# A change to a kernel

A Trainium2 kernel in raw Bass. Each change is traced through the code before it is run; then its result is given, and at the end why.

## The inputs

The reference program's inputs, by name, type and shape:

~~~text
L0_attn_x: float32 [4, 2048, 512]
L0_attn_W_kv_down: float32 [512, 128]
L0_attn_W_k_up: float32 [128, 512]
L0_attn_W_v_up: float32 [128, 512]
L0_attn_W_q: float32 [512, 512]
L0_attn_W_q_rope: float32 [512, 32]
L0_attn_W_k_rope: float32 [128, 32]
L0_attn_W_o: float32 [512, 512]
L0_ffn_W_r: float32 [512, 512]
L0_ffn_W_k: float32 [512, 512]
L0_ffn_W_v: float32 [512, 512]
L0_ffn_mu_r: float32 [512]
L0_ffn_mu_k: float32 [512]
L0_c: float32 [4, 512]
L0_wmod: float32 [512, 3072]
~~~

## The kernel

This version passes the check below. Parts that the changes do not touch are left out, as marked.

~~~python
from contextlib import ExitStack
import concourse.bass as bass
from concourse import mybir
F32 = mybir.dt.float32
F32R = mybir.dt.float32r
BF16 = mybir.dt.bfloat16
ALU = mybir.AluOpType
ACT = mybir.ActivationFunctionType
AX_X = mybir.AxisListType.X
P = 128
NB, T, D = 4, 2048, 512
NH, HD, DR = 16, 32, 32
DC = 128
CH = 512
NCH = NB * T // CH
TCH = T // CH
NC = D // P
TB = CH // P
GH = P // HD
NG = NH // GH
NU = NG * NB
SCALE = (HD + DR) ** -0.5
# ... lines 23 to 26 left out
def waits(eng, *pairs):
    pairs = [(sem, v if isinstance(v, int) else eng.snap(v)) for sem, v in pairs]
    for sem, v in pairs:
        eng.wait_ge(sem, v)
def wait_alone(eng, sem, value, mark):
    eng.wait_ge(sem, value)
    eng.sem_inc(mark, 1)
def three_pass(mm, out, stat, mov, first=True, last=True):
    mm(out, stat[0], mov[0], start=first, stop=False)
    mm(out, stat[1], mov[0], start=False, stop=False)
    return mm(out, stat[0], mov[1], start=False, stop=last)
def setup(nc, keep, dram, scratch):
    with ExitStack() as ctx:
        sb = lambda n, s, d: ctx.enter_context(nc.sbuf_tensor("mod_" + n, s, d))
        sem = lambda n: ctx.enter_context(nc.semaphore("mod_" + n))
# ... lines 42 to 46 left out
        ps_col = ctx.enter_context(nc.psum_tensor("mod_ps_col", [P, 6 * NC, NB], F32))
        ps_row = ctx.enter_context(nc.psum_tensor("mod_ps_row", [NB, 2, D], F32))
# ... lines 49 to 52 left out
        block = ctx.enter_context(nc.Block())
# ... lines 54 to 62 left out
        def _(act):
            act.wait_ge(c_in, 16 * NC)
            nc.scalar.activation(e_t[:], c_t[:], ACT.Exp, scale=-1.0).then_inc(e_done, 1)
        @block.gpsimd
        def _(pool):
            pool.memset(keep["ident_f"][:], 0.0).then_inc(fill, 1)
            pool.memset(keep["ident_b"][:], 0.0).then_inc(fill, 1)
            pool.memset(keep["mask_kq"][:], 0.0).then_inc(fill, 1)
            pool.memset(keep["mask_qk"][:], 0.0).then_inc(fill, 1)
            pool.wait_ge(fill, 4)
            for name in ("ident_f", "ident_b"):
                pool.affine_select(out=keep[name][:], in_=keep[name][:], compare_op=ALU.not_equal, fill=1.0,
                                   base=0, pattern=[[-1, P]], channel_multiplier=1).then_inc(filled, 1)
            pool.affine_select(out=keep["mask_kq"][:], in_=keep["mask_kq"][:], compare_op=ALU.is_ge, fill=MASKED,
                               base=0, pattern=[[1, P]], channel_multiplier=-1).then_inc(filled, 1)
            pool.affine_select(out=keep["mask_qk"][:], in_=keep["mask_qk"][:], compare_op=ALU.is_ge, fill=MASKED,
                               base=0, pattern=[[-1, P]], channel_multiplier=1).then_inc(filled, 1)
        @block.vector
        def _(dve):
# ... lines 82 to 86 left out
            dve.memset(keep["minus_half"][:], -0.5)
            dve.memset(keep["ones32"][:], 1.0)
            link(dve.memset(keep["carry_flag"][:], 1.0))
            for n in range(0, NCH, TCH):
                dve.memset(keep["carry_flag"][:, n:n + 1], 0.0)
            dve.wait_ge(e_done, 1)
            link(dve.tensor_scalar(e_t[:], e_t[:], 1.0, None, ALU.add))
            link(dve.reciprocal(e_t[:], e_t[:]))
            dve.tensor_tensor(s_t[:], c_t[:], e_t[:], ALU.mult).then_inc(s_ready, 1)
            dve.wait_ge(col_ready, 1)
            for part, (idx, plus) in enumerate(((0, 0.0), (1, 1.0), (3, 0.0), (4, 1.0))):
                for b in range(NB):
                    dve.tensor_scalar(keep["mod"][:, part, :, b * TCH:(b + 1) * TCH],
                                      ps_col[:, idx * NC:(idx + 1) * NC, b:b + 1].broadcast_to([P, NC, TCH]),
                                      plus, None, ALU.add)
            dve.wait_ge(row_ready, 1)
            link(dve.tensor_copy(graw[:], ps_row[:]))
            link(dve.scalar_tensor_tensor(out=gabs[:], in0=graw[:], scalar=-1.0, in1=graw[:], op0=ALU.mult, op1=ALU.max))
            link(dve.tensor_scalar(graw[:], graw[:], 0.0, 2.0, ALU.is_ge, ALU.mult))
            link(dve.tensor_scalar(graw[:], graw[:], -1.0, None, ALU.add))
            dve.scalar_tensor_tensor(out=gate[:], in0=gabs[:], scalar=0.25, in1=graw[:],
                                     op0=ALU.max, op1=ALU.mult).then_inc(gate_ready, 1)
        @block.tensor
        def _(pe):
            pe.wait_ge(w_in, 16)
            pe.wait_ge(s_ready, 1)
            for i in range(6 * NC):
                for c in range(NC):
                    mm = pe.matmul(ps_col[:, i, :], wmod[:, c, i * P:(i + 1) * P], s_t[:, c, :],
                                   start=(c == 0), stop=(c == NC - 1))
            mm.then_inc(col_ready, 1)
            for j, part in enumerate((2, 5)):
                for c in range(NC):
                    mm = pe.matmul(ps_row[:, j, :], s_t[:, c, :], wmod[:, c, part * D:(part + 1) * D],
                                   start=(c == 0), stop=(c == NC - 1))
            mm.then_inc(row_ready, 1)
def projection(nc, keep, dram, scratch):
    with ExitStack() as ctx:
        sb = lambda n, s, d: ctx.enter_context(nc.sbuf_tensor("prj_" + n, s, d))
        sem = lambda n: ctx.enter_context(nc.semaphore("prj_" + n))
# ... lines 127 to 149 left out
        ps_t = ctx.enter_context(nc.psum_tensor("prj_ps_t", [P, NC, CH], F32))
        ps = ctx.enter_context(nc.psum_tensor("prj_ps_proj", [P, 4, CH], F32))
# ... lines 152 to 162 left out
        IDX = {g: i for i, g in enumerate(GRP)}
        USES = [len(range(s, NGRP, 4)) for s in range(4)]
        HI = {g: i + 1 for i, g in enumerate(["c", "q0", "q1", "q2", "q3", "k0", "k1", "k2", "k3"])}
# ... lines 166 to 174 left out
        sp_mark, dve_mark, pool_mark = sem("sp_mark"), sem("dve_mark"), sem("pool_mark")
        block = ctx.enter_context(nc.Block())
        @block.sync
        def _(sp):
# ... lines 179 to 198 left out
            def body(n, load_x, load_tab):
                if load_x:
                    wait_alone(sp, xn_ready, TB * (n + 1) + TB, sp_mark)
                    sp.dma_start(x_sb[:], x_v[n + 2]).then_inc(x_in, 16)
                wait_alone(sp, hi_ready, len(HI) * n + HI["q3"], sp_mark)
                sp.dma_start(to["q_hi"][n], as_f32(q[0][:])).then_inc(st_q, 16)
                wait_alone(sp, *was_taken("q3", n), sp_mark)
                wait_alone(sp, *was_taken("q2", n), sp_mark)
                wait_alone(sp, *was_taken("q1", n), sp_mark)
                wait_alone(sp, *was_taken("q0", n), sp_mark)
                sp.dma_start(to["q_lo"][n], as_f32(q[1][:])).then_inc(st_q, 16)
                wait_alone(sp, rot_hi, 2 * n + 2, sp_mark)
# ... lines 211 to 214 left out
                wait_alone(sp, rot_lo, 2 * n + 2, sp_mark)
                for j in range(2):
                    sp.dma_start(to_r[1][j][n], as_f32(rot[1][:, j, None, :]).broadcast_to([DR, NG, CH])).then_inc(st_r, 16)
                wait_alone(sp, hi_ready, len(HI) * n + HI["k3"], sp_mark)
                sp.dma_start(to["k_hi"][n], as_f32(k[0][:])).then_inc(st_k, 16)
                for g in ("k3", "k2", "k1", "k0"):
                    wait_alone(sp, *was_taken(g, n), sp_mark)
                sp.dma_start(to["k_lo"][n], as_f32(k[1][:])).then_inc(st_k, 16)
                for g in ("v0", "v1", "v2", "v3"):
                    wait_alone(sp, *was_taken(g, n), sp_mark)
# ... lines 225 to 232 left out
        def _(dve):
            for t in taken:
                dve.sem_inc(t, 1)
            dve.wait_ge(w_in, 16 * 10)
            for i, (raw, (hi, lo)) in enumerate(weights):
                dve.wait_ge(w_hi, i + 1)
                dve.tensor_tensor(lo[:], raw[:], as_f32(hi[:]), ALU.subtract).then_inc(w_lo, 1)
            def layernorm(n):
# ... lines 241 to 247 left out
                dve.tensor_scalar(veps[:], mv[:, :, 1], EPS, None, ALU.add).then_inc(veps_done, 1)
            def normalise(n, reuse):
                dve.wait_ge(rstd_done, n + 1)
                if reuse:
                    dve.wait_ge(t_ready, NC * n)
                for m in range(TB):
                    dve.tensor_scalar(xn[:, m, :], x_sb[:, m, :], mv[:, m, 0:1], rstd[:, m:m + 1],
                                      ALU.subtract, ALU.mult).then_inc(xn_ready, 1)
            def modulate(n, reuse):
                for c in range(NC):
# ... lines 258 to 260 left out
                    dve.tensor_scalar(h_f[:, c, :], ps_t[:, c, :], keep["mod"][:, 1, c, bass.ds(n, 1)],
                                      keep["mod"][:, 0, c, bass.ds(n, 1)], ALU.mult, ALU.add).then_inc(hf_ready, 1)
            def rotate(g, j, n, reuse):
# ... lines 264 to 267 left out
                dve.tensor_tensor(rot_a[:, j, :], ps[0:DR, b, :], rot_tab[0:DR, :], ALU.mult).then_inc(rot_mul, 1)
                dve.tensor_tensor(rot_b[:, j, :], ps[DR:2 * DR, b, :], rot_tab[DR:2 * DR, :], ALU.mult).then_inc(taken[b], 1)
# ... lines 270 to 273 left out
                dve.tensor_tensor(rot_f[:, j, :], rot_a[:, j, :], rot_b[:, j, :], ALU.add).then_inc(rot_sum, 1)
# ... lines 275 to 280 left out
            def body(n, nxt, reuse):
                rotate("qr", 0, n, reuse)
                low_part("c", ckv[1][:], ckv[0][:], n, None, 0)
                if nxt:
                    layernorm(n + 1)
                low_part("q0", q[1][:, 0, :], q[0][:, 0, :], n, st_q, 32)
                if nxt:
                    normalise(n + 1, True)
                for g in range(1, 3):
                    low_part(f"q{g}", q[1][:, g, :], q[0][:, g, :], n, st_q, 32)
                if nxt:
# ... lines 292 to 297 left out
            normalise(0, False)
# ... lines 299 to 304 left out
        def _(act):
            for s in (st_q, st_k, st_v, st_r):
                act.sem_inc(s, 1)
# ... lines 308 to 325 left out
            def body(n, nxt):
# ... lines 327 to 330 left out
                if nxt:
# ... lines 332 to 345 left out
        def _(pool):
            def inv_std(n):
                pool.wait_ge(veps_done, n + 1)
                pool.tensor_tensor(rstd[:], veps[:], keep["minus_half"][:], ALU.pow).then_inc(rstd_done, 1)
# ... lines 350 to 356 left out
            def body(n, nxt):
                low_rotary(0, n)
                if nxt:
# ... lines 360 to 368 left out
        def _(pe):
            mm = pe.matmul
            def transposes(n, reuse):
# ... lines 372 to 374 left out
                for c in range(NC):
                    for m in range(TB):
                        last = pe.transpose(ps_t[:, c, m * P:(m + 1) * P], xn[:, m, c * P:(c + 1) * P], keep["ident_f"][:])
                    last.then_inc(t_ready, 1)
            def over_channels(g, w, lo_col, width, n):
                pe.wait_ge(*bank_free(g, n))
                for c in range(NC):
                    last = three_pass(mm, ps[0:width, IDX[g] % 4, :],
                                      [a[:, c, lo_col:lo_col + width] for a in w], [a[:, c, :] for a in h],
                                      first=(c == 0), last=(c == NC - 1))
                last.then_inc(grp_ready, 1)
            def from_latent(g, stat, mov, width, n):
                pe.wait_ge(*bank_free(g, n))
                three_pass(mm, ps[0:width, IDX[g] % 4, :], stat, mov).then_inc(grp_ready, 1)
            def body(n, nxt):
# ... lines 390 to 394 left out
                if nxt:
                    transposes(n + 1, True)
                over_channels("q3", w_q, 3 * P, P, n)
                pe.wait_ge(*was_taken("c", n))
                from_latent("kr", [a[:] for a in w_kr], [a[:] for a in ckv], 2 * DR, n)
                for g in range(NG):
                    from_latent(f"k{g}", [a[:, 0, g * P:(g + 1) * P] for a in w_up], [a[:] for a in ckv], P, n)
                for m in range(TB):
                    from_latent(f"v{m}", [a[:, m * P:(m + 1) * P] for a in ckv], [a[:, 1, :] for a in w_up], P, n)
            pe.wait_ge(w_lo, len(weights))
            transposes(0, False)
            with pe.Fori(0, NCH - 1) as n:
                body(n, True)
            body(NCH - 1, False)
STEPS = [TB * (j + 1) for j in range(TCH)]
# ... lines 410 to 442 stand in the diff
        sb = lambda n, s, d: ctx.enter_context(nc.sbuf_tensor("att_" + n, s, d))
        sem = lambda n: ctx.enter_context(nc.semaphore("att_" + n))
        k_a = sb("k_a", [P, GH, T], F32R)
        k_b = sb("k_b", [2 * HD + 1, GH, T], F32R)
        q_a = [sb(f"q_a{j}", [P, GH, CH], F32R) for j in range(TCH)]
# ... lines 448 to 460 stand in the diff
        v_in = [sem(f"v_in{j}") for j in range(TCH)]
        m_in = [sem(f"m_in{j}") for j in range(TCH)]
        scores_ready = sem("scores_ready")
        probs_ready = sem("probs_ready")
        pv_done = sem("pv_done")
# ... lines 466 to 471 stand in the diff
        max_ready = sem("max_ready")
        ones_ready = sem("ones_ready")
        PLAN = max_schedule()
# ... lines 475 to 504 stand in the diff
            return NPIECE * (u - 1 if j < 2 else u) + NAHEAD + ORDER.index((j, "turn")) + 1
        sp_mark, dve_mark, pool_mark = sem("sp_mark"), sem("dve_mark"), sem("pool_mark")
        block = ctx.enter_context(nc.Block())
        @block.sync
        def _(sp):
            heads = {a: scratch[a].rearrange("n (h r) t -> n r h t", h=GH) for a in ("q_hi", "q_lo", "k_hi", "k_lo")}
            def rotary(a, i):
                return scratch[a][i][:, None, :].broadcast_to([DR, GH, CH])
            def load_q(u, j):
                i = TCH * u + j
                for row, src in ((0, heads["q_hi"][i]), (HD, rotary("qr_hi", i)),
                                 (2 * HD, heads["q_hi"][i]), (3 * HD, rotary("qr_hi", i))):
                    sp.dma_start(as_f32(q_a[j][row:row + HD, :, :]), src).then_inc(q_in[j], 16)
                for row, src in ((0, heads["q_lo"][i]), (HD, rotary("qr_lo", i))):
                    sp.dma_start(as_f32(q_b[j][row:row + HD, :, :]), src).then_inc(q_in[j], 16)
            def load_k(u, j):
                i = TCH * u + j
                for row, src in ((0, heads["k_hi"][i]), (HD, rotary("kr_hi", i)),
                                 (2 * HD, heads["k_lo"][i]), (3 * HD, rotary("kr_lo", i))):
                    sp.dma_start(as_f32(k_a[row:row + HD, :, j * CH:(j + 1) * CH]), src).then_inc(k_in[j], 16)
                for row, src in ((0, heads["k_hi"][i]), (HD, rotary("kr_hi", i))):
                    sp.dma_start(as_f32(k_b[row:row + HD, :, j * CH:(j + 1) * CH]), src).then_inc(k_in[j], 16)
            def load_v(u, j):
                sp.dma_start(v[:, j, :, :], scratch["v"][TCH * u + j]).then_inc(v_in[j], 16)
            def place_max(u, j):
                wait_alone(sp, piece_taken, turned(u, j), sp_mark)
                sp.dma_start(as_f32(q_b[j][2 * HD:2 * HD + 1, :, :]).rearrange("o h (r t) -> o (h r) t", t=P),
                             as_f32(neg_max[:, j, :])).then_inc(m_in[j], 16)
            def store_o(u, j):
                wait_alone(sp, o_ready, TCH * u + j + 2, sp_mark)
                sp.dma_start(scratch["o"][TCH * u + j], o_sb[:]).then_inc(o_stored, 16)
            def body(u, nxt):
                for j in range(TCH - 1):
# ... lines 538 to 549 stand in the diff
                        if j == 1:
                            place_max(u + 1, 0)
                    load_q(u + 1, TCH - 1)
                store_o(u, TCH - 1)
                if nxt:
                    place_max(u + 1, 1)
            for j in range(TCH):
                load_k(0, j)
                load_q(0, j)
                load_v(0, j)
            place_max(0, 0)
            place_max(0, 1)
            with sp.Fori(0, NU - 1) as u:
                body(u, True)
            body(NU - 1, False)
# ... lines 565 to 582 stand in the diff
                act.wait_ge(o_ready, TCH * u + j + 1)
                act.copy(o_raw[:], ps_o[:]).then_inc(o_copied, 1)
            def body(u):
                for j in range(TCH):
                    for i in range(STEPS[j]):
                        exponentials(u, j, i)
                        if i == 0 and j:
                            take_output(u, j - 1)
                take_output(u, TCH - 1)
            with act.Fori(0, NU) as u:
                body(u)
        @block.vector
# ... lines 595 to 601 stand in the diff
                    j, seq, bank = item[0], NPIECE * u + place + n, (place + n) % MBANKS
                    dve.wait_ge(piece_ready, seq + 1)
                    if item[1] == "turn":
# ... lines 605 to 615 stand in the diff
                                      ALU.max).then_inc(piece_taken, 1)
# ... lines 617 to 643 stand in the diff
                        place += len(part)
                        if n < len(extra):
                            extra[n]()
            maxima(0, AHEAD, 0)
            with dve.Fori(0, NU - 1) as u:
                body(u, True)
# ... lines 650 to 670 stand in the diff
        def _(pe):
            mm = pe.matmul
            pe.sem_inc(pv_done, RING)
            pe.wait_ge(ones_ready, 1)
# ... lines 675 to 693 stand in the diff
                    if kc == 0:
                        pe.wait_ge(q_in[j], loads(u))
                    pe.wait_ge(k_in[kc], loads(u))
                width = CH if kc < j else (r + 1) * P
                last = mm(ps_m[:, bank, 0:width], q_a[j][:, hh, r * P:(r + 1) * P], k_a[:, hh, kc * CH:kc * CH + width],
                          start=True, stop=(kc < j))
                if kc == j:
# ... lines 701 to 740 stand in the diff
                    parts = [lambda hh=hh: scores(u, j, i, hh) for hh in range(GH) if s < NSTEP]
                    if before:
                        parts.append(lambda: weighted_values(u, *before))
                    items = kept_items(s, nxt)
# ... lines 745 to 752 stand in the diff
            with pe.Fori(0, NU - 1) as u:
                body(u, True)
            body(NU - 1, False)
def feedforward(nc, keep, dram, scratch, out):
    with ExitStack() as ctx:
        sb = lambda n, s, d: ctx.enter_context(nc.sbuf_tensor("ffn_" + n, s, d))
        sem = lambda n: ctx.enter_context(nc.semaphore("ffn_" + n))
        pair = lambda n, s: (sb(n + "_hi", s, F32R), sb(n + "_lo", s, F32R))
        w_o, w_r, w_k, w_v = (pair(n, [P, NC, D]) for n in ("w_o", "w_r", "w_k", "w_v"))
        mu = sb("mu", [P, 2, NC], F32)
        gate = sb("gate", [P, NB, 2, D], F32)
        att_f = sb("att_f", [P, NG, CH], F32)
        att = pair("att", [P, NG, CH])
        x_sb = sb("x_sb", [P, TB, D], F32)
        x1 = sb("x1", [P, TB, D], F32)
# ... lines 768 to 779 left out
        ps_t = ctx.enter_context(nc.psum_tensor("ffn_ps_t2", [P, NC, CH], F32))
        ps = ctx.enter_context(nc.psum_tensor("ffn_ps_ffn", [P, 4, CH], F32))
# ... lines 782 to 797 left out
        IDX = {g: i for i, g in enumerate(GRP)}
        def skipped(g, n):
            return 1 if isinstance(n, int) and n == NCH - 1 and g[0] in "kv" else 0
# ... lines 801 to 806 left out
        def o_ready(m, n):
            return (grp_ready, m + 1) if isinstance(n, int) and n == 0 else ready(f"o{m}", n - 1)
        def o_taken(m, n):
            return (taken[m], 1) if isinstance(n, int) and n == 0 else was_taken(f"o{m}", n - 1)
        sp_mark, dve_mark, pool_mark = sem("sp_mark"), sem("dve_mark"), sem("pool_mark")
        block = ctx.enter_context(nc.Block())
        @block.sync
        def _(sp):
# ... lines 815 to 821 left out
            for i, name in enumerate(("w_o", "w_r", "w_k", "w_v")):
# ... lines 823 to 833 left out
            def body(n, ahead):
                if ahead:
                    wait_alone(sp, att_lo, NG * (n + 2), sp_mark)
                    sp.dma_start(att_f[:], att_v[n + 2]).then_inc(att_in, 16)
                    wait_alone(sp, x1_ready, TB * (n + 2), sp_mark)
                    sp.dma_start(x_sb[:], x_v[n + 2]).then_inc(x_in, 16)
                wait_alone(sp, y_ready, TB * n + TB + 1, sp_mark)
# ... lines 841 to 847 left out
        def _(dve):
            dve.sem_inc(x1_copied, 1)
            dve.sem_inc(y_ready, 1)
# ... lines 851 to 853 left out
            for i, w in enumerate((w_r, w_k, w_v)):
# ... lines 855 to 858 left out
            def attention_out(n):
                b = n // TCH
                dve.wait_ge(x1_copied, TB * n + 1)
                for m in range(TB):
                    dve.wait_ge(*o_ready(m, n))
                    dve.tensor_tensor(x1[:, m, :], ps[:, m, :], gate[:, bass.ds(b, 1), 0, :].rearrange("p o d -> p (o d)"),
                                      ALU.mult).then_inc(taken[m], 1)
            def layernorm(n):
# ... lines 867 to 873 left out
                dve.tensor_scalar(veps[:], mv[:, :, 1], EPS, None, ALU.add).then_inc(veps_done, 1)
            def normalise(n):
                dve.wait_ge(rstd_done, n + 1)
                for m in range(TB):
                    dve.tensor_scalar(xn[:, m, :], x1[:, m, :], mv[:, m, 0:1], rstd[:, m:m + 1],
                                      ALU.subtract, ALU.mult).then_inc(xn_ready, 1)
            def modulate(n, reuse):
# ... lines 881 to 883 left out
                dve.tensor_scalar(h2[:, :, 0:1], h2[:, :, CH:CH + 1], keep["carry_flag"][:, bass.ds(n, 1)], None,
                                  ALU.mult).then_inc(carry_ready, 1)
                dve.wait_ge(carry_ready, n + 2)
                for c in range(NC):
                    dve.wait_ge(t_ready, NC * n + c + 1)
                    dve.tensor_scalar(h2[:, c, 1:1 + CH], ps_t[:, c, :], keep["mod"][:, 3, c, bass.ds(n, 1)],
                                      keep["mod"][:, 2, c, bass.ds(n, 1)], ALU.mult, ALU.add).then_inc(h2_ready, 1)
            def mix(n, c):
# ... lines 892 to 894 left out
                for j in range(2):
                    dve.scalar_tensor_tensor(out=mix_f[:, c % 2, j, :], in0=diff[:, c, :], scalar=mu[:, j, c:c + 1],
                                             in1=h2[:, c, 0:CH], op0=ALU.mult, op1=ALU.add).then_inc(mix_ready, 1)
            def mix_low(n, c):
                for j, dst in enumerate((mix_r, mix_k)):
# ... lines 900 to 907 left out
            def value_out(n, m):
                dve.wait_ge(*ready(f"v{m}", n))
                dve.wait_ge(gate_ready, TB * n + m + 1)
                dve.tensor_tensor(gate_r[:, m, :], ps[:, m, :], gate_r[:, m, :], ALU.mult).then_inc(taken[m], 1)
            def body(n, nxt):
                if nxt:
# ... lines 914 to 917 left out
                if nxt:
                    normalise(n + 1)
                    modulate(n + 1, True)
                for c in range(NC):
                    value_out(n, c)
                    if nxt:
# ... lines 924 to 926 left out
                if nxt:
# ... lines 928 to 930 left out
            normalise(0)
# ... lines 932 to 939 left out
        def _(act):
            act.sem_inc(y_stored, 1)
            act.wait_ge(w_in, 16)
            act.copy(w_o[0][:], att_f[:]).then_inc(w_hi, 1)
            for i, w in enumerate((w_r, w_k, w_v)):
# ... lines 945 to 950 left out
            def mix_high(n):
                for c in range(NC):
                    for j, dst in enumerate((mix_r, mix_k)):
# ... lines 954 to 963 left out
            def body(n, nxt):
                if nxt:
# ... lines 966 to 980 left out
                if nxt:
# ... lines 982 to 988 left out
        def _(pool):
# ... lines 990 to 993 left out
            def residual(n):
                for m in range(TB):
                    pool.wait_ge(x_in, 16 * n + 16)
                    pool.wait_ge(*o_taken(m, n))
                    pool.tensor_tensor(x1[:, m, :], x1[:, m, :], x_sb[:, m, :], ALU.add).then_inc(x1_ready, 1)
            def inv_std(n):
                pool.wait_ge(veps_done, n + 1)
                pool.tensor_tensor(rstd[:], veps[:], keep["minus_half"][:], ALU.pow).then_inc(rstd_done, 1)
# ... lines 1002 to 1006 left out
            def body(n, nxt):
                b = n // TCH
                if nxt:
                    low_attention(n + 1)
                for m in range(TB):
                    wait_alone(pool, *was_taken(f"r{m}", n), pool_mark)
                    pool.tensor_tensor(gate_r[:, m, :], gate_r[:, m, :],
                                       gate[:, bass.ds(b, 1), 1, :].rearrange("p o d -> p (o d)"), ALU.mult).then_inc(gate_ready, 1)
                if nxt:
# ... lines 1016 to 1020 left out
                if nxt:
                    shift(n + 1)
                for m in range(TB):
                    pool.wait_ge(*was_taken(f"v{m}", n))
                    pool.wait_ge(x1_copied, TB * n + m + 2)
                    pool.tensor_tensor(x1_kept[:, m, :], x1_kept[:, m, :], gate_r[:, m, :], ALU.add).then_inc(y_ready, 1)
# ... lines 1027 to 1035 left out
        def _(pe):
            mm = pe.matmul
            def token_rows(g, act_pair, w, m, n):
                pe.wait_ge(*bank_free(g, n))
                for c in range(NC):
                    last = three_pass(mm, ps[:, m, :], [a[:, c, m * P:(m + 1) * P] for a in act_pair],
                                      [a[:, c, :] for a in w], first=(c == 0), last=(c == NC - 1))
                last.then_inc(grp_ready, 1)
            def attention_out(n, reuse):
                pe.wait_ge(att_lo, NG * n + NG)
                for m in range(TB):
                    if reuse:
                        pe.wait_ge(*bank_free(f"o{m}", n - 1))
                    for c in range(NG):
                        last = three_pass(mm, ps[:, m, :], [a[:, c, m * P:(m + 1) * P] for a in att],
                                          [a[:, c, :] for a in w_o], first=(c == 0), last=(c == NG - 1))
                    last.then_inc(grp_ready, 1)
            def transposes(n, reuse):
# ... lines 1054 to 1056 left out
                for c in range(NC):
                    for m in range(TB):
                        last = pe.transpose(ps_t[:, c, m * P:(m + 1) * P], xn[:, m, c * P:(c + 1) * P], keep["ident_f"][:])
                    last.then_inc(t_ready, 1)
            def keys(m, n):
                pe.wait_ge(*bank_free(f"k{m}", n))
                for c in range(NC):
                    last = three_pass(mm, ps[:, m, :], [a[:, c, m * P:(m + 1) * P] for a in w_k],
                                      [a[:, c, :] for a in mix_k], first=(c == 0), last=(c == NC - 1))
                last.then_inc(grp_ready, 1)
            def body(n, nxt):
# ... lines 1068 to 1070 left out
                if nxt:
# ... lines 1072 to 1074 left out
                if nxt:
# ... lines 1076 to 1079 left out
            for i in range(3):
                pe.wait_ge(w_in, 16 * (i + 2))
                pe.wait_ge(w_lo, i + 1)
                for c in range(NC):
                    for m in range(NC):
                        last = pe.transpose(ps_t[:, c, m * P:(m + 1) * P], att_f[:, m, c * P:(c + 1) * P], keep["ident_f"][:])
                    last.then_inc(w_turned, 1)
# ... lines 1087 to 1092 left out
def rope_table():
    import numpy as np
    inv_freq = (np.float32(1.0) / np.float32(10000.0) ** (np.arange(0, DR, 2, dtype=np.float32) / np.float32(DR))).astype(np.float32)
    angle = np.outer(np.arange(T, dtype=np.float32), inv_freq).astype(np.float32).T
# ... lines 1097 to 1100 left out
def adaln_block(nc, dram, out):
# ... lines 1102 to 1109 left out
    with ExitStack() as ctx:
        sb = lambda n, s, d: ctx.enter_context(nc.sbuf_tensor(n, s, d))
        keep = {
            "ident_f": sb("ident_f", [P, P], F32), "ident_b": sb("ident_b", [P, P], BF16),
            "mask_kq": sb("mask_kq", [P, P], BF16), "mask_qk": sb("mask_qk", [P, P], BF16),
            "ones32": sb("ones32", [P, HD], F32), "minus_half": sb("minus_half", [P, TB], F32),
# ... lines 1116 to 1118 left out
        setup(nc, keep, dram, scratch)
        projection(nc, keep, dram, scratch)
        attention(nc, keep, scratch)
        feedforward(nc, keep, dram, scratch, out)
# ... lines 1123 to 1128 left out
def kernel(**inputs):
# ... lines 1130 to 1135 left out
    for short, name in _INS.items():
# ... lines 1137 to 1142 left out
    out = nc.dram_tensor("out_dram", (NB, T, D), _mybir.dt.float32, kind="ExternalOutput").ap()
# ... lines 1144 to 1146 left out
~~~

## The check

Each version is built for the chip and then run in the instruction-level simulator with its race detector on. The run must end, and the outputs must be finite and agree with the reference within bounds. A version can fail by a data race, a semaphore race, a deadlock, NaN or inf, wrong values, a read of memory that it has not written, or a refusal by the build. The simulator fills memory that was never written with NaN and refuses most reads of bytes that still belong to an earlier tile.

## Change 1, to the kernel above

~~~diff
--- before.py
+++ after.py
@@ -410,33 +410,31 @@
 FIRST = [sum(STEPS[:j]) for j in range(TCH)]
 NSTEP = sum(STEPS)
 RING = 4
+SBANKS = 3
 MBANKS = 3
-DVE_SHARES = ([(0, 1), 2, 3], [], [(3, 4), 7, 10], [(2, 3), 5, 6, 8, 11])
-def sum_shares():
-    dve, pool = [], []
-    for j in range(TCH):
-        mine = [x if isinstance(x, tuple) else (x,) for x in DVE_SHARES[j]]
-        left = [i for i in range(STEPS[j]) if all(i not in x for x in mine)]
-        dve += [(j, x) for x in mine]
-        pool += [(j, x) for x in ([tuple(left[:2])] + [(i,) for i in left[2:]] if left else [])]
-    return dve, pool
+SHARE_OF = ("TTTT", "GGGGTGGG", "GGGTGGGTGGGG", "GGVVGVGTGGTGGGGG")
+def step_width(s):
+    j = max(j for j in range(TCH) if FIRST[j] <= s)
+    return CH - max(0, s - FIRST[j] - TB * j) * P
+def sum_shares(who):
+    out = []
+    for j, owners in enumerate(SHARE_OF):
+        mine = [i for i, o in enumerate(owners) if o == who]
+        if mine:
+            out += [(j, (mine[0], mine[1]))] + [(j, (i,)) for i in mine[2:]]
+    return out
 def max_pieces(j):
-    return [(j, hh, r, kc) for hh in range(GH) for r in range(TB) for kc in range(j + 1)]
-def spread(items, steps):
-    out, done = {}, 0
-    for i, s in enumerate(steps):
-        upto = len(items) * (i + 1) // len(steps)
-        out[s] = items[done:upto]
-        done = upto
-    return out
+    return [(j, hh, r, kc) for kc in range(j + 1) for hh in range(GH) for r in range(TB)]
 def max_schedule():
     plan = {s: [] for s in range(NSTEP + 1)}
-    for j, steps, turn in ((2, range(0, 9), 10), (3, range(9, 21), 22), (0, range(31, 34), 35), (1, range(34, NSTEP), NSTEP)):
-        for s, items in spread(max_pieces(j), steps).items():
-            plan[s] += items
+    for j, steps, turn in ((2, range(0, 10), 11), (3, range(10, 22), 23), (0, range(30, 33), 34), (1, range(33, NSTEP), NSTEP)):
+        items, seen, done = max_pieces(j), 0, 0
+        for s in steps:
+            seen += step_width(s)
+            upto = len(items) * seen // sum(map(step_width, steps))
+            plan[s] += items[done:upto]
+            done = upto
         plan[turn].append((j, "turn"))
-    for j in range(TCH):
-        plan[min(FIRST[j] + STEPS[j] + 1, NSTEP)].append((j, "den"))
     return plan
 def attention(nc, keep, scratch):
     with ExitStack() as ctx:
@@ -448,13 +446,14 @@
         q_b = [sb(f"q_b{j}", [2 * HD + 1, GH, CH], F32R) for j in range(TCH)]
         v = sb("v", [P, TCH, TB, P], F32)
         probs = [sb(f"probs{i}", [P, GH, CH], F32) for i in range(RING)]
-        sums = {"dve": sb("sum_dve", [P, GH, CH], F32), "pool": sb("sum_pool", [P, GH, CH], F32)}
+        sum_v, sum_g = (sb(n, [P, GH, CH], F32) for n in ("sum_v", "sum_g"))
         piece_max = sb("piece_max", [P, TCH, GH * TB, TCH], F32)
         row_max = sb("row_max", [P, TCH, GH * TB], F32)
         neg_max = sb("neg_max", [GH * TB, TCH, P], F32R)
         o_raw, rden, o_sb = (sb(n, [P, CH], F32) for n in ("o_raw", "rden", "o_sb"))
-        ps_s = [ctx.enter_context(nc.psum_tensor(f"att_ps_s{i}", [P, 2, CH], F32)) for i in range(2)]
+        ps_s = [ctx.enter_context(nc.psum_tensor(f"att_ps_s{i}", [P, CH], F32)) for i in range(SBANKS)]
         ps_o = ctx.enter_context(nc.psum_tensor("att_ps_o", [P, CH], F32))
+        ps_d = ctx.enter_context(nc.psum_tensor("att_ps_d", [P, CH], F32))
         ps_m = ctx.enter_context(nc.psum_tensor("att_ps_m", [P, MBANKS, CH], F32))
         q_in = [sem(f"q_in{j}") for j in range(TCH)]
         k_in = [sem(f"k_in{j}") for j in range(TCH)]
@@ -466,6 +465,8 @@
         sum_dve = sem("sum_dve")
         sum_pool = sem("sum_pool")
         o_copied = sem("o_copied")
+        den_ready = sem("den_ready")
+        rden_ready = sem("rden_ready")
         o_ready = sem("o_ready")
         o_stored = sem("o_stored")
         piece_ready, piece_taken = sem("piece_ready"), sem("piece_taken")
@@ -475,30 +476,26 @@
         ORDER = [item for s in range(NSTEP + 1) for item in PLAN[s]]
         AHEAD = max_pieces(0) + [(0, "turn")] + max_pieces(1) + [(1, "turn")]
         NPIECE = len(ORDER)
-        assert NPIECE % MBANKS == 0 and NSTEP % RING == 0
+        assert NSTEP % RING == 0
         NAHEAD = len(AHEAD)
-        SHARES = dict(zip(("dve", "pool"), sum_shares()))
-        COUNT = {"dve": lambda j, x: 4 if (j, x) == (0, (0, 1)) else 2, "pool": lambda j, x: 1}
-        done, per_unit = {}, {}
-        for eng in ("dve", "pool"):
-            total = 0
-            for j, x in SHARES[eng]:
-                total += COUNT[eng](j, x)
-                for i in x:
-                    done[j, i] = (eng, total)
-            per_unit[eng] = total
-        sum_sem = {"dve": sum_dve, "pool": sum_pool}
+        SHARES = {who: sum_shares(who) for who in "VG"}
+        SUM_SEM, SUM_PER = {"V": sum_dve, "G": sum_pool}, {"V": 2, "G": 1}
+        PER_UNIT = {who: SUM_PER[who] * len(SHARES[who]) for who in "VG"}
+        def heads_ready(u, s, hh):
+            return GH * (NSTEP * u + s) + hh + 1 + SBANKS
         def summed(u, j, i):
-            eng, total = done[j, i]
-            return sum_sem[eng], per_unit[eng] * (u + 1) + total
-        def all_summed(u, j):
-            return [(sum_sem[e], per_unit[e] * (u + 1) + max(done[j, i][1] for i in range(STEPS[j]) if done[j, i][0] == e))
-                    for e in owners(j)]
-        def owners(j):
-            return sorted({done[j, i][0] for i in range(STEPS[j])})
+            who = SHARE_OF[j][i]
+            at = next(n for n, (jj, steps) in enumerate(SHARES[who]) if jj == j and i in steps)
+            return SUM_SEM[who], PER_UNIT[who] * (u + 1) + SUM_PER[who] * (at + 1)
+        CLOSED = [j for j in range(TCH) if set(SHARE_OF[j]) != {"T"}]
+        def denominators_ready(u, j):
+            if j not in CLOSED:
+                return pv_done, NSTEP * u + FIRST[j] + STEPS[j] + RING
+            return den_ready, len(CLOSED) * u + CLOSED.index(j) + 2
+        DEN_AT = {min(FIRST[j] + STEPS[j] + 1, NSTEP): j for j in range(TCH)}
         STEP_OF = [(j, i) for j in range(TCH) for i in range(STEPS[j])]
         def kept_items(s, nxt):
-            return [it for it in PLAN[s] if nxt or it[0] >= 2 or it[1] == "den"]
+            return [it for it in PLAN[s] if nxt or it[0] >= 2]
         def turned(u, j):
             if isinstance(u, int) and u == 0 and j < 2:
                 return AHEAD.index((j, "turn")) + 1
@@ -538,12 +535,12 @@
                     if j >= 1:
                         place_max(u, j + 1)
                     if nxt:
-                        wait_alone(sp, scores_ready, 2 * NSTEP * u + 2 * (FIRST[j] + STEPS[j]), sp_mark)
+                        wait_alone(sp, scores_ready, GH * (NSTEP * u + FIRST[j] + STEPS[j]), sp_mark)
                         load_q(u + 1, j)
                     store_o(u, j)
                 if nxt:
                     for j in range(TCH):
-                        wait_alone(sp, scores_ready, 2 * NSTEP * u + 2 * (FIRST[TCH - 1] + TB * (j + 1)), sp_mark)
+                        wait_alone(sp, scores_ready, GH * (NSTEP * u + FIRST[TCH - 1] + TB * (j + 1)), sp_mark)
                         load_k(u + 1, j)
                         wait_alone(sp, pv_done, NSTEP * u + FIRST[TCH - 1] + TB * (j + 1) + RING, sp_mark)
                         load_v(u + 1, j)
@@ -565,18 +562,20 @@
             sp.wait_ge(o_stored, 16 * NU * TCH + 1)
         @block.scalar
         def _(act):
-            act.sem_inc(probs_ready, 1)
+            act.sem_inc(probs_ready, SBANKS)
             act.sem_inc(o_copied, 1)
             def exponentials(u, j, i):
                 s = FIRST[j] + i
                 c0 = max(0, i - TB * j) * P
-                pv_old = NSTEP * u + s + 1
-                sem_old, sum_old = summed(u if s >= RING else u - 1, *STEP_OF[(s - RING) % NSTEP])
-                for hp in range(2):
-                    act.wait_ge(scores_ready, 2 * NSTEP * u + 2 * s + hp + 1)
-                    if hp == 0:
-                        waits(act, (pv_done, pv_old), (sem_old, sum_old))
-                    act.activation(probs[s % RING][:, 2 * hp:2 * hp + 2, c0:CH], ps_s[hp][:, :, c0:CH], ACT.Exp,
+                old = (s - RING) % NSTEP
+                for hh in range(GH):
+                    act.wait_ge(scores_ready, GH * (NSTEP * u + s) + hh + 1)
+                    if hh == 0:
+                        need = [(pv_done, NSTEP * u + s + 1)]
+                        if SHARE_OF[STEP_OF[old][0]][STEP_OF[old][1]] != "T":
+                            need.append(summed(u if s >= RING else u - 1, *STEP_OF[old]))
+                        waits(act, *need)
+                    act.activation(probs[s % RING][:, hh, c0:CH], ps_s[(GH * s + hh) % SBANKS][:, c0:CH], ACT.Exp,
                                    scale=SCALE).then_inc(probs_ready, 1)
             def take_output(u, j):
                 act.wait_ge(pv_done, NSTEP * u + FIRST[j] + STEPS[j] + RING)
@@ -595,7 +594,8 @@
         def _(dve):
             dve.sem_inc(o_ready, 1)
             dve.sem_inc(o_stored, 1)
-            dve.sem_inc(sum_dve, per_unit["dve"])
+            dve.sem_inc(sum_dve, PER_UNIT["V"])
+            dve.sem_inc(rden_ready, 1)
             dve.memset(as_f32(k_b[2 * HD:2 * HD + 1, :, :]), 1.0).then_inc(ones_ready, 1)
             def maxima(u, items, place):
                 for n, item in enumerate(items):
@@ -605,11 +605,6 @@
                         dve.tensor_scalar(neg_max[:, j, :], ps_m[0:GH * TB, bank, 0:P], -1.0, None,
                                           ALU.mult).then_inc(piece_taken, 1)
                         continue
-                    if item[1] == "den":
-                        dve.reciprocal(rden[:], ps_m[:, bank, :]).then_inc(piece_taken, 1)
-                        waits(dve, (piece_taken, seq + 1), (o_copied, TCH * u + j + 2), (o_stored, 16 * (TCH * u + j) + 1))
-                        dve.tensor_tensor(o_sb[:], o_raw[:], rden[:], ALU.mult).then_inc(o_ready, 1)
-                        continue
                     _, hh, r, kc = item
                     width = CH if kc < j else (r + 1) * P
                     dve.tensor_reduce(piece_max[:, j, hh * TB + r, kc:kc + 1], ps_m[:, bank, 0:width], AX_X,
@@ -617,27 +612,32 @@
                     if item == max_pieces(j)[-1]:
                         dve.wait_ge(piece_taken, seq + 1)
                         dve.tensor_reduce(row_max[:, j, :], piece_max[:, j, :, 0:j + 1], AX_X, ALU.max).then_inc(max_ready, 1)
-            def sum_halves(u, j, steps):
-                def half(hp):
-                    acc = sums["dve"][:, 2 * hp:2 * hp + 2, :]
-                    s = FIRST[j] + steps[-1]
-                    c0 = max(0, steps[-1] - TB * j) * P
-                    new = probs[s % RING][:, 2 * hp:2 * hp + 2, :]
-                    dve.wait_ge(probs_ready, 2 * NSTEP * u + 2 * s + hp + 2)
-                    if len(steps) == 2:
-                        first = probs[(FIRST[j] + steps[0]) % RING][:, 2 * hp:2 * hp + 2, :]
-                        dve.tensor_tensor(acc[:, :, c0:CH], first[:, :, c0:CH], new[:, :, c0:CH], ALU.add).then_inc(sum_dve, 1)
-                        if c0:
-                            dve.tensor_copy(acc[:, :, 0:c0], first[:, :, 0:c0]).then_inc(sum_dve, 1)
-                    else:
-                        dve.wait_ge(sum_dve, summed(u, j, steps[0])[1] - 2)
-                        dve.tensor_tensor(acc[:, :, c0:CH], acc[:, :, c0:CH], new[:, :, c0:CH], ALU.add).then_inc(sum_dve, 1)
-                return [lambda hp=hp: half(hp) for hp in range(2)]
+            def normalise(u, j):
+                dve.wait_ge(*denominators_ready(u, j))
+                dve.reciprocal(rden[:], ps_d[:]).then_inc(rden_ready, 1)
+                waits(dve, (rden_ready, TCH * u + j + 2), (o_copied, TCH * u + j + 2), (o_stored, 16 * (TCH * u + j) + 1))
+                dve.tensor_tensor(o_sb[:], o_raw[:], rden[:], ALU.mult).then_inc(o_ready, 1)
+            def add_up(u, j, steps, hp):
+                acc = sum_v[:, 2 * hp:2 * hp + 2, :]
+                s = FIRST[j] + steps[-1]
+                c0 = CH - step_width(s)
+                new = probs[s % RING][:, 2 * hp:2 * hp + 2, c0:CH]
+                dve.wait_ge(probs_ready, heads_ready(u, s, 2 * hp + 1))
+                if len(steps) == 2:
+                    first = probs[(FIRST[j] + steps[0]) % RING][:, 2 * hp:2 * hp + 2, :]
+                    dve.tensor_tensor(acc, first, new, ALU.add).then_inc(sum_dve, 1)
+                else:
+                    dve.wait_ge(sum_dve, summed(u, j, steps[0])[1] - 2)
+                    dve.tensor_tensor(acc[:, :, c0:CH], acc[:, :, c0:CH], new, ALU.add).then_inc(sum_dve, 1)
             def body(u, nxt):
                 place = NAHEAD
-                halves = {FIRST[j] + x[-1] + 1: sum_halves(u, j, x) for j, x in SHARES["dve"]}
+                shares = {FIRST[j] + x[-1] + 1: (j, x) for j, x in SHARES["V"]}
                 for s in range(NSTEP + 1):
-                    items, extra = kept_items(s, nxt), halves.get(s, [])
+                    items, extra = kept_items(s, nxt), []
+                    if s in shares:
+                        extra = [lambda hp=hp: add_up(u, *shares[s], hp) for hp in range(2)]
+                    if s in DEN_AT:
+                        extra.append(lambda: normalise(u, DEN_AT[s]))
                     for n in range(len(extra) + 1):
                         part = items[len(items) * n // (len(extra) + 1):len(items) * (n + 1) // (len(extra) + 1)]
                         maxima(u, part, place)
@@ -650,21 +650,20 @@
             body(NU - 1, False)
         @block.gpsimd
         def _(pool):
-            pool.sem_inc(sum_pool, per_unit["pool"])
-            acc = sums["pool"]
+            pool.sem_inc(sum_pool, PER_UNIT["G"])
+            pool.sem_inc(den_ready, 1)
             def body(u):
-                for j, steps in SHARES["pool"]:
+                for j, steps in SHARES["G"]:
                     s = FIRST[j] + steps[-1]
-                    c0 = max(0, steps[-1] - TB * j) * P
-                    new = probs[s % RING]
-                    pool.wait_ge(probs_ready, 2 * NSTEP * u + 2 * s + 3)
+                    c0 = CH - step_width(s)
+                    new = probs[s % RING][:, :, c0:CH]
+                    pool.wait_ge(probs_ready, heads_ready(u, s, GH - 1))
                     if len(steps) == 2:
-                        before = ORDER.index((j - 1, "den")) + 1 if j > 1 else 0
-                        pool.wait_ge(piece_ready, NPIECE * u + NAHEAD + before)
-                        pool.tensor_tensor(acc[:], probs[(FIRST[j] + steps[0]) % RING][:], new[:], ALU.add).then_inc(sum_pool, 1)
+                        pool.wait_ge(den_ready, len(CLOSED) * u + CLOSED.index(j) + 1)
+                        pool.tensor_tensor(sum_g[:], probs[(FIRST[j] + steps[0]) % RING][:], new, ALU.add).then_inc(sum_pool, 1)
                     else:
                         pool.wait_ge(sum_pool, summed(u, j, steps[0])[1] - 1)
-                        pool.tensor_tensor(acc[:, :, c0:CH], acc[:, :, c0:CH], new[:, :, c0:CH], ALU.add).then_inc(sum_pool, 1)
+                        pool.tensor_tensor(sum_g[:, :, c0:CH], sum_g[:, :, c0:CH], new, ALU.add).then_inc(sum_pool, 1)
             with pool.Fori(0, NU) as u:
                 body(u)
         @block.tensor
@@ -675,19 +674,15 @@
             def loads(u):
                 return 6 * 16 * (u + 1)
             def maximum(unit, item, place, u):
-                j, seq, bank = item[0], NPIECE * unit + place, place % MBANKS
+                j, bank = item[0], place % MBANKS
                 if place >= MBANKS:
-                    pe.wait_ge(piece_taken, seq - MBANKS + 1)
+                    used = place - MBANKS
+                    if NAHEAD <= place < NAHEAD + MBANKS:
+                        used = max(used, max(p for p in range(NAHEAD, NAHEAD + NPIECE) if p % MBANKS == bank) - NPIECE)
+                    pe.wait_ge(piece_taken, NPIECE * unit + used + 1)
                 if item[1] == "turn":
                     pe.wait_ge(max_ready, TCH * u + j + 1)
                     pe.transpose(ps_m[0:GH * TB, bank, 0:P], row_max[:, j, :], keep["ident_f"][:]).then_inc(piece_ready, 1)
-                    return
-                if item[1] == "den":
-                    waits(pe, *all_summed(unit, j))
-                    for e in owners(j):
-                        last = over_keys(ps_m[:, bank, :], lambda hh: keep["ones32"][:], sums[e],
-                                         start=(e == owners(j)[0]), stop=(e == owners(j)[-1]))
-                    last.then_inc(piece_ready, 1)
                     return
                 _, hh, r, kc = item
                 if hh == 0 and r == 0:
@@ -701,40 +696,57 @@
                     last = mm(ps_m[:, bank, width - P:width], keep["ident_b"][:], keep["mask_qk"][:], start=False, stop=True)
                 last.then_inc(piece_ready, 1)
             def scores(u, j, i, hh):
-                s, hp = FIRST[j] + i, hh // 2
+                s = FIRST[j] + i
+                at, bank = GH * s + hh, (GH * s + hh) % SBANKS
                 c0 = max(0, i - TB * j) * P
-                if hh % 2 == 0:
-                    need = [(probs_ready, 2 * NSTEP * u + max(2 * s + hp - 2, -1) + 2)]
-                    if i == 0 and hh == 0:
-                        need.append((m_in[j], 16 * u + 16))
-                    if i == TB * j and hh == 0:
-                        need.append((k_in[j], loads(u)))
-                    waits(pe, *need)
-                out = ps_s[hp][:, hh % 2, c0:CH]
+                used = at - SBANKS if at >= SBANKS else max(k for k in range(GH * NSTEP) if k % SBANKS == bank) - GH * NSTEP
+                need = [(probs_ready, GH * NSTEP * u + used + 1 + SBANKS)]
+                if i == 0 and hh == 0:
+                    need.append((m_in[j], 16 * u + 16))
+                if i == TB * j and hh == 0:
+                    need.append((k_in[j], loads(u)))
+                waits(pe, *need)
+                out = ps_s[bank]
                 diagonal = i >= TB * j
-                mm(out, k_a[:, hh, i * P:(i + 1) * P], q_a[j][:, hh, c0:CH], start=True, stop=False)
-                last = mm(out, k_b[:, hh, i * P:(i + 1) * P], q_b[j][:, hh, c0:CH], start=False, stop=not diagonal)
+                mm(out[:, c0:CH], k_a[:, hh, i * P:(i + 1) * P], q_a[j][:, hh, c0:CH], start=True, stop=False)
+                last = mm(out[:, c0:CH], k_b[:, hh, i * P:(i + 1) * P], q_b[j][:, hh, c0:CH], start=False, stop=not diagonal)
                 if diagonal:
-                    last = mm(ps_s[hp][:, hh % 2, c0:c0 + P], keep["ident_b"][:], keep["mask_kq"][:], start=False, stop=True)
-                if hh % 2:
-                    last.then_inc(scores_ready, 1)
+                    last = mm(out[:, c0:c0 + P], keep["ident_b"][:], keep["mask_kq"][:], start=False, stop=True)
+                last.then_inc(scores_ready, 1)
             def over_keys(out, stat, mov, start, stop, c0=0):
                 for hh in range(GH):
                     last = mm(out[hh * HD:(hh + 1) * HD, c0:CH], stat(hh), mov[:, hh, c0:CH],
                               start=start, stop=stop, skip_group_check=True)
                 return last
+            ones = lambda hh: keep["ones32"][:]
             def weighted_values(u, j, i):
                 s = FIRST[j] + i
-                pe.wait_ge(probs_ready, 2 * NSTEP * u + 2 * s + 3)
+                c0 = max(0, i - TB * j) * P
+                pe.wait_ge(probs_ready, heads_ready(u, s, GH - 1))
                 if i == 0:
                     pe.wait_ge(o_copied, TCH * u + j + 1)
                 if i == TB * j:
                     pe.wait_ge(v_in[j], 16 * u + 16)
-                over_keys(ps_o, lambda hh: v[:, i // TB, i % TB, hh * HD:(hh + 1) * HD], probs[s % RING], start=(i == 0),
-                          stop=(i == STEPS[j] - 1), c0=max(0, i - TB * j) * P).then_inc(pv_done, 1)
+                last = over_keys(ps_o, lambda hh: v[:, i // TB, i % TB, hh * HD:(hh + 1) * HD], probs[s % RING],
+                                 start=(i == 0), stop=(i == STEPS[j] - 1), c0=c0)
+                if SHARE_OF[j][i] == "T":
+                    first = i == SHARE_OF[j].index("T")
+                    if first:
+                        pe.wait_ge(rden_ready, TCH * u + j + 1)
+                    last = over_keys(ps_d, ones, probs[s % RING], start=first,
+                                     stop=(j not in CLOSED and i == STEPS[j] - 1), c0=c0)
+                last.then_inc(pv_done, 1)
+            def close_denominators(u, j):
+                if "T" not in SHARE_OF[j]:
+                    pe.wait_ge(rden_ready, TCH * u + j + 1)
+                owners = [o for o in "VG" if o in SHARE_OF[j]]
+                waits(pe, *[summed(u, j, SHARE_OF[j].rindex(o)) for o in owners])
+                for o in owners:
+                    last = over_keys(ps_d, ones, {"V": sum_v, "G": sum_g}[o],
+                                     start=("T" not in SHARE_OF[j] and o == owners[0]), stop=(o == owners[-1]))
+                last.then_inc(den_ready, 1)
             def body(u, nxt):
                 place = NAHEAD
-                unit_of = lambda it: u if it[0] >= 2 or it[1] == "den" else u + 1
                 before = None
                 for s in range(NSTEP + 1):
                     j, i = STEP_OF[s] if s < NSTEP else (TCH, 0)
@@ -745,8 +757,10 @@
                     for n, part in enumerate(parts):
                         part()
                         for it in items[len(items) * n // len(parts):len(items) * (n + 1) // len(parts)]:
-                            maximum(u, it, place, unit_of(it))
+                            maximum(u, it, place, u if it[0] >= 2 else u + 1)
                             place += 1
+                    if DEN_AT.get(s) in CLOSED:
+                        close_denominators(u, DEN_AT[s])
                     before = (j, i)
             for place, item in enumerate(AHEAD):
                 maximum(0, item, place, 0)
~~~

### Trace

1. The hunks, in order.
- Schedule: `SHARE_OF` replaces `DVE_SHARES`; piece order becomes `kc` outermost; `max_schedule` weights by `step_width`, and the "den" items go.
- Buffers: `sum_v`, `sum_g`; `ps_s` becomes three [P, CH] tensors; `ps_d` is new; `ps_m` stays at three banks.
- Semaphores: `den_ready` and `rden_ready` are new. The assertion `NPIECE % MBANKS == 0` goes.
- SP: `scores_ready` waits count `GH` per step.
- ACT: one exponential per head; the slot-reuse wait on the sums skips "T" steps.
- DVE: `normalise` and `add_up`.
- Pool: waits `den_ready` before restarting `sum_g`.
- PE: `maximum` has new bank reuse; `scores` uses rotating banks; `weighted_values` also feeds `ps_d`; `close_denominators` is new.

2. Constants: STEPS = 4, 8, 12, 16; FIRST = 0, 4, 12, 24; NSTEP = 40; NU = 16. Pieces are 16+32+48+64 = 160, plus four turns, so NPIECE = 164 and NAHEAD = 16+1+32+1 = 50. PSUM holds 3 (`ps_s`) + 1 + 1 + 3 = 8 banks of 2 KiB, which is the whole PSUM the Trainium skill gives. The two sum buffers replace two of the same shape.

3. Since 164 % 3 = 2, does a `ps_m` bank get overwritten across units? Both engines use `place % MBANKS`, with places 50..213 in each unit but the last.
- At place 50 (bank 2), the previous unit's last user is 212, so `used` = max(47, 48) = 48. The wait is 164u+49, exactly the count after the old place 212.
- Place 51 (bank 0): the old user is 213, `used` = 49, wait 164u+50.
- Place 52 (bank 1): the old user is 211, giving 47, but 49 is taken; that wait covers everything earlier.
- In unit 0 the true predecessors are 47, 48, 49, all covered. From place 53 on, place−3 is right.

The branch `NAHEAD <= place < NAHEAD + MBANKS` closes what the assertion used to guarantee.

4. `scores`: `at` = 4s+hh, bank `at % 3`, and `probs_ready` starts at 3. For at >= 3 the wait is 160u+at+1, the count after exponential at−3. Across units, 157, 158, 159 sit in banks 1, 2, 0. At at = 0, `used` = −1 and the wait is 160u+3, which includes 159; at = 1 gives 160u+1 (through 157); at = 2 gives 160u+2 (through 158). In unit 0 the initial 3 meets all three. Heads use distinct whole banks, so PE writing one never meets ACT reading it.

5. Probability slots. `exponentials` waits `pv_done` >= 40u+s+1; with RING = 4 credited, that is step s−4 finished. For a "T" step, the `ps_d` matmul is in `weighted_values` before `last.then_inc(pv_done, 1)`, and matmuls complete in order per the Trainium skill, so `pv_done` covers both reads. For a "G" or "V" step `summed` adds the adder's count. At s = 0..3 the old steps are 36..39, all "G", and `pool.sem_inc(sum_pool, PER_UNIT["G"])` (6+9+10 = 25) credits them. `heads_ready(u, s, hh)` is 4(40u+s)+hh+4, the count after that head.

6. Partial widths: can an accumulator start with a narrow step and leave columns unwritten?
- First "T" is i = 0, 4, 3, 7 for j = 0..3. Only from i > 4j is c0 nonzero, so each starts at full width.
- "G" pairs are (0, 1) for j = 1, 2, 3, full; the "V" pair is (2, 3) of j = 3, full. Later steps add only `c0:CH`.
- `start` in `over_keys` falls once in each 32-partition quadrant, because every head writes its own; later matmuls accumulate onto set bits.

These shapes close.

7. `ps_d` reuse. The first "T" of group j waits `rden_ready` >= 4u+j+1, with one credit, so the reciprocal of the previous group has finished. DVE reads after `pv_done` for j = 0 (value 40u+8: four steps plus RING) and after `den_ready` >= 3u+idx+2 otherwise. `sum_g` restarts after `den_ready` >= 3u+idx+1, that is, after the previous close. `sum_v` restarts only in j = 3, after `normalise(u-1, 3)` waited on the close. Pool's credit to `den_ready` precedes PE's first increment, because every close waits on a Pool sum issued later than `pool.sem_inc(den_ready, 1)`; an early wait cannot be met by the wrong increment.

8. Does DVE block in `normalise(u, 1)` while PE still needs it to drain pieces? Both are at s = 13; PE closes only after all items of that step.
- Widths for j = 3's steps: 256, 128, nine of 512, then 384; total 5376. Cumulative items: s = 12 gives 64·896/5376 → 10; s = 13 gives 64·1408/5376 → 16. So s = 13 has six items.
- DVE takes `items[0:3]`, then normalises, then `items[3:6]`. PE's items 3, 4, 5 need only items 0, 1, 2 taken.

All six are issued, then the close. Three banks fit exactly; a fourth leftover item would have been a cycle.

9. The other normalisations. At s = 5, j = 0 needs `pv_done` of step 3, issued by PE in s = 4, and `o_copied` from ACT after exponential step 4; its slot 0 needs only step 0, a "T". At s = 25 there are no items. At s = 40 the only item is the turn of j = 1, which PE issues before the close without needing DVE's `normalise`, since its maxima ended at s = 39. `add_up` at s = 28 has no items; at s = 30 it needs `probs_ready` of step 29, whose scores PE issued earlier.

10. Pool's restart delays: the pair at steps 12, 13 waits for the close at s = 13, while the exponential needing it is step 16. Steps 24, 25 wait for the close at s = 25, needed by step 28. Neither forms a cycle. PE's first "T" of j = 2 runs in s = 16, after DVE's s = 13.

11. Turns and loads. Turns are at 11 and 23 for j = 2, 3, before scores 12 and 24; `place_max` follows `store_o` of j−2, normalised at s = 5 and 13. Next-unit j = 0 pieces start at s = 30, needing `k_in[0]`, loaded after scores through step 27. j = 1 pieces start at s = 33 and need `k_in[1]`, loaded after step 31 and before SP blocks on turn 0 at s = 34. So neither waits on itself.

With `kc` outermost, `hh == 0 and r == 0` still marks the first piece of every `kc`, so each `k_in[kc]` is awaited, and `max_pieces(j)[-1]` is still last. `max_ready` increments in order 2, 3, 0, 1, matching `TCH * u + j + 1`. `plan[11]` and `plan[34]` hold the turn first, as both engines read them.

12. Last unit: `kept_items` drops j < 2 on both engines, so places agree. Step 13 keeps its six items, since they belong to j = 3. The lambdas using `s` run inside the same iteration. New operands are legal: DVE reads one PSUM tensor in `reciprocal`, and Pool touches only SBUF.

13. Weighing: no count disagrees and no cycle was found. The riskiest access is the `ps_d` close against DVE draining `ps_m` at s = 13; the 3/3 split of six items over three banks closes it. Remaining doubt is in the omitted lines and builder limits. The forecast is a pass.

Verdict before the run: it passes the check (chance of passing: 87 in 100).

### Result

The version passed the check.

## Why change 1 passed

A near version deadlocked:

~~~text
DeadlockException: Deadlock detected!
simulate(): machine quiescent with 52 timeline(s) still parked — deadlock:
  core 0 I-1419: parked on SemWait { wait: SyncWait { sync_type: semaphore, id: 169, ant_name: Some("att_piece_taken"), wait_mode: sem_ge_imm, wait_value: Some(17), wait_reg: None }, receive_overhead_ns: 0 }
  core 0 I-1677: parked on SemWait { wait: SyncWait { sync_type: semaphore, id: 158, ant_name: Some("att_scores_ready"), wait_mode: sem_ge_reg, wait_value: None, wait_reg: Some("Activation_tmp_1673") }, receive_overhead_ns: 4 }
[cut]
~~~

From that version to this one:

~~~diff
--- before.py
+++ after.py
@@ -675,8 +675,10 @@
                 return 6 * 16 * (u + 1)
             def maximum(unit, item, place, u):
-                j, seq, bank = item[0], NPIECE * unit + place, place % MBANKS
+                j, bank = item[0], place % MBANKS
                 if place >= MBANKS:
-                    used = max(p for p in range(NAHEAD, NAHEAD + NPIECE) if p % MBANKS == bank) - NPIECE
-                    pe.wait_ge(piece_taken, NPIECE * unit + (max(place - MBANKS, used) if place < NAHEAD + MBANKS else place - MBANKS) + 1)
+                    used = place - MBANKS
+                    if NAHEAD <= place < NAHEAD + MBANKS:
+                        used = max(used, max(p for p in range(NAHEAD, NAHEAD + NPIECE) if p % MBANKS == bank) - NPIECE)
+                    pe.wait_ge(piece_taken, NPIECE * unit + used + 1)
                 if item[1] == "turn":
                     pe.wait_ge(max_ready, TCH * u + j + 1)
~~~

The easiest place to break is `ps_m` bank reuse in `maximum`. NPIECE is 164, not a multiple of 3, so places 50 and 51 need more than `place - MBANKS`. The passing lines limit that raise: `if NAHEAD <= place < NAHEAD + MBANKS:`. Place 51, for example, waits for 164u+50, because old place 213 used bank 0.

The near version tested only `place < NAHEAD + MBANKS`, so places 3 to 49 of the first maxima got the raise too. At place 3, bank 0, `used` is 213−164 = 49, and PE waits for `piece_taken` >= 50. Only places 0 to 2 have been issued, so DVE can bring at most 3 counts. PE stops before it issues the pieces that would raise the count.

The message's 17 equals `turned(0, 0)`: 16 pieces and the turn. The first parked entry is likely SP's `place_max(0, 0)`, and the `scores_ready` entry is likely ACT waiting for PE. Both are downstream; no PE entry on 50 is visible in the cut message.

The rule comes from the code: PE's reuse wait on `piece_taken` may ask only for counts from pieces that PE has already issued. Whole-run order is otherwise kept by `place - MBANKS`, one rotation back.

On a chip. No chip run of this version is shown, and a pass in the simulator leaves that open.

The trace in hindsight. The forecast was right. Step 3 decided it, for the unit boundary: waits of 164u+49, 164u+50 and 164u+50 recount correctly. It quoted the branch but tested places 50 to 53 and never places 3 to 49, where the near version hung; the lower bound `NAHEAD <= place` was not credited.

Step 4 is false in "Heads use distinct whole banks": `at` 0 and 3, heads 0 and 3 of step 0, share bank 0. The `probs_ready` wait, 4 at `at` 3 in unit 0, keeps them apart.

Step 8's six items at s = 13, split three and three, recount correctly. The pass settles step 13's doubt about omitted lines and builder limits for this check only.

To carry over. When a ring's item count per unit stops being a multiple of its banks, check the special reuse wait at the unit boundary, and also the prologue places: each must wait only for counts from items already issued.
